# A change to a kernel

A Trainium2 kernel in raw Bass. Each change is traced through the code before it is run; then its result is given, and at the end why.

## The inputs

From the reference program:

~~~python
kernel_name = 'mk_gps_d1_gnn_r8_6ba634'
~~~

The reference program's inputs, by name, type and shape:

~~~text
x: float32 [6250, 256]
src: int32 [200000]
dst: int32 [200000]
L0_gnn_W_l: float32 [256, 256]
L0_gnn_b_l: float32 [256]
L0_gnn_W_r: float32 [256, 256]
L0_gnn_W_ln: float32 [256, 256]
L0_mix_w_qkv: float32 [256, 768]
L0_mix_b_qkv: float32 [768]
L0_mix_kln_g: float32 [32]
L0_mix_kln_b: float32 [32]
L0_mix_vln_g: float32 [32]
L0_mix_vln_b: float32 [32]
L0_mix_w1: float32 [256, 256]
L0_mix_b1: float32 [256]
L0_mix_w2: float32 [256, 256]
L0_mix_b2: float32 [256]
L0_ffn_Wr: float32 [256, 8]
L0_ffn_W1s: float32 [256, 1024]
L0_ffn_b1s: float32 [1024]
L0_ffn_W2s: float32 [1024, 256]
L0_ffn_b2s: float32 [256]
L0_ffn_W1p: float32 [8, 256, 1024]
L0_ffn_b1p: float32 [8, 1024]
L0_ffn_W2p: float32 [8, 1024, 256]
L0_ffn_b2p: float32 [8, 256]
~~~

## The kernel

This version passes the check below. Parts that the changes do not touch are left out, as marked.

~~~python
import concourse.bass as bass
from concourse import mybir
from contextlib import ExitStack
F32 = mybir.dt.float32
I16 = mybir.dt.int16
I32 = mybir.dt.int32
U32 = mybir.dt.uint32
ALU = mybir.AluOpType
ACT = mybir.ActivationFunctionType
AX = mybir.AxisListType.X
RMAX = bass.bass_isa.ReduceOp.max
IND = bass.IndirectOffsetOnAxis
ds = bass.ds
P = 128
NODES, D = 6250, 256
EDGES = 200000
NT = -(-NODES // P)
NP = NT * P
KD = D // P
U = 7
RING = 4
KT = 7
KI = -(-NT // KT)
NKV = NT
SLOT = ((0, 1), (2, 3), (4, 5), (6,))
# ... lines 26 to 31 stand in the diff
KF = F // P
E, TOPK = 8, 2
AHEAD = 2
PADROWS = NP + P
AREA = NP + P
SLOTS = E * AREA + P
BOTH = 2 * P
LAG = -(-(E * (BOTH - 1) + 1) // (TOPK * P))
PICK = LAG + 1
# ... lines 41 to 51 left out
RW = D + 2
Q = 4
WIN = P // Q
PARTS = [tuple(u for u in (2 * j, 2 * j + 1) if u < U) for j in range(Q)]
BEYOND = 64
def node_steps(eng, p_r, begin, step, plain, flush=None):
    touched = eng.alloc_register("touched")
    eng.reg_mov(p_r, 0)
    def both(edges):
        with eng.If_lt(p_r, 1):
            step(0, edges, second=False)
        with eng.Else():
            step(eng.snap(p_r, min_val=1, max_val=NT - 1), edges)
        eng.reg_add(p_r, p_r, 1)
    with eng.Fori(KI, NI) as it:
        edges = begin(it)
# ... lines 68 to 72 left out
    if flush is not None:
        flush()
    p = eng.snap(p_r, min_val=0, max_val=NT - 1)
    with eng.Fori(p, NT):
        both(None)
    step(NT, None, first=False)
class Word:
    def __init__(self, eng, row, most, name="word"):
        self.eng, self.row, self.most = eng, row, most
        self.word = eng.alloc_register(name)
    def look_up(self, it):
        self.eng.reg_mov(self.word, self.eng.value_load(self.row[:, ds(NI - it, 1)], min_val=0, max_val=self.most))
    def now(self):
        return self.eng.snap(self.word, min_val=0, max_val=self.most)
class Own:
    def __init__(self, eng, sem, ready):
        self.eng, self.sem, self.ready = eng, sem, ready
        self.done = eng.alloc_register("own_done")
        eng.reg_mov(self.done, 0)
    def mark(self, ins):
        ins.then_inc(self.sem, 1)
        self.eng.reg_add(self.done, self.done, 1)
# ... lines 95 to 97 left out
    def step(self, ins, constant_wait=False):
        ins.then_inc(self.sem, 1)
        self.eng.reg_add(self.done, self.done, 1)
# ... lines 101 to 103 left out
def gps_layer(nc, x, idx, dst, wl, bl, wr, wln, wkv, bkv, wq, bq, kvg, kvb, w1, b1, w2, b2, wrt,
# ... lines 105 to 107 left out
    with ctx:
        def sb(name, shape, dt=F32):
            return ctx.enter_context(nc.sbuf_tensor(name, shape, dt))
# ... lines 111 to 137 left out
        w1s_s = sb("w1s_s", [P, KD, F])
        b1s_s = sb("b1s_s", [P, KF])
        w2s_s = sb("w2s_s", [P, KF, D])
        b2s_s = sb("b2s_s", [P, D])
        rows4 = sb("rows4", [P, 4, D])
        xr_s, x2_s, xf_s, o_s = (rows4[:, i, :] for i in range(4))
        hmask_s, wq_s = rows4[:, 0:2, :], rows4[:, 2:4, :]
        m1_s = sb("m1_s", [P, KD, D])
        c1_s = sb("c1_s", [P, KD])
        region = sb("region", [P, NT * D + RING * U * RW])
        x_s = region[:, 0:NT * D].rearrange("p (t d) -> p t d", d=D)
# ... lines 149 to 158 stand in the diff
        b1p_s = region[:, at + E * D:at + E * (D + KF)].rearrange("p (e j) -> p e j", j=KF)
        assert at + E * (D + KF) <= NT * D
        late = sb("late", [P, NT * RW])
        agg_s = late[:, :].rearrange("p (t d) -> p t d", d=RW)
        dst_s = sb("dst_s", [P, (NG + 2) * U], I16)
        row_s = sb("row_s", [P, (NG + 2) * U], mybir.dt.uint8)
# ... lines 165 to 171 stand in the diff
        part_s = sb("part_s", [P, RW])
        NS = NG + 2
        span_s = sb("span_s", [1, 2 * NS], I32)
        word_s = sb("word_s", [1, 3, NI + 1], I32)
        hot_flat = onehot[:, :, :].rearrange("p a b -> p (a b)")
        tile_i = hot_flat[:, 0:2 * NS].bitcast(I32)
        node_i = hot_flat[:, 2 * NS:3 * NS].bitcast(I32)
        xg_s, yg_s, gb2_s = ([late[:, (2 * i + h) * RW:][:, 0:RW] for h in range(2)] for i in range(3))
        yg_s, gb2_s = ([a[:, 0:D] for a in b] for b in (yg_s, gb2_s))
        tick_s = [late[0:1, 6 * RW + h * KF:][:, 0:KF] for h in range(4)]
        pad_s = late[:, 7 * RW:8 * RW]
        stok_s = [sb(f"stok_s{h}", [P, 1], I32) for h in range(2)]
# ... lines 184 to 188 left out
        stok2_s = sb("stok2_s", [P, 2], I32)
        next2_s = sb("next2_s", [P, 2], I32)
        gate2_s = sb("gate2_s", [P, 2])
        pick_s = sb("pick_s", [1, 2], I32)
        pad_i = sb("pad_i", [1, E], I32)
# ... lines 194 to 198 left out
        dst32_s = flat[:, 0:(NG + 2) * U].bitcast(I32)
        rel_s = flat[:, 0:(NG + 2) * U]
# ... lines 201 to 206 left out
        list_rows = down_flat[0:1, 2 * Q * NS:2 * Q * NS + 4 * NI]
# ... lines 208 to 237 left out
        posi_s = sb("posi_s", [P, TOPK], I32)
# ... lines 239 to 242 left out
        tabi_s = late[0:1, tab_at + 4 * LIST:tab_at + 7 * LIST].bitcast(I32).rearrange("p (a b) -> p a b", b=LIST)
        bkv_s = act_s[0:1, :, :].rearrange("p a b -> p (a b)")
        nti_s = sb("nti_s", [1, 2, E], I32)
# ... lines 246 to 254 left out
                 p_h[0][:, :, :].rearrange("p a b -> p (a b)"), p_h[1][:, :, :].rearrange("p a b -> p (a b)"))[i % 4]
                for i in range(NT)]
        p_win, p_place = p_agg0[:, 0:RW], p_agg1[:, 0:RW]
        p_mix, p_gnn = (p_a[:, i:i + 2, :].rearrange("p a b -> p (a b)") for i in (0, 2))
        HALF = KF // 2
        up_bank = (p_h[0], p_h[1], p_a)
        h_wide = [up_bank[j // 2 % 3][:, j % 2 * 2:j % 2 * 2 + 2, :].rearrange("p a b -> p (a b)") for j in range(KF)]
        h_one = [p_h[j // HALF][:, j % HALF, :] for j in range(KF)]
# ... lines 263 to 269 stand in the diff
            pick taken rows rin rb dt dtc dh dgl dy dyg dw1 dw2
            bp w1p0 w1p1 w2p0 w2p1 pads tok0 tok1 bias0 bias1 xg0 xg1 yt ytc yh ygl yy yg0 yg1 scat""".split()
        S = {n: sem(f"s_{n}") for n in names}
        s_row = [sem(f"s_row{b}") for b in range(RING)]
        block = ctx.enter_context(nc.Block())
        def rows(ap, t, n=P):
            return ap[ds(t * n, n), :]
        def at_group(it, b):
            return it * -RING + (RING * NI + 1 - b)
# ... lines 279 to 288 left out
        for i, of in enumerate((kvg, kvb)):
            for r in range(P // HC):
                loads_late.append((kcol_s[r * HC:(r + 1) * HC, i:i + 1], of[0:1, 0:HC].rearrange("o d -> d o")))
        WLATE = 16 * len(loads_late)
        WTS = 16 * len(loads)
        @block.sync
        def _(sp):
            for c in range(NT // XCH):
                sp.dma_start(x_s[:, c * XCH:(c + 1) * XCH, :],
                             x[c * XCH * P:(c + 1) * XCH * P, :].rearrange("(t p) d -> p t d", p=P)
# ... lines 299 to 312 stand in the diff
            sp.dma_start(out[NP:NP + P // 2, :], zero_s[0:P // 2, :]).then_inc(S["ost"], 16)
            sp.wait_ge(S["xnst"], 16 * (NT // XCH))
            for to, of in loads_late:
                sp.dma_start(to, of).then_inc(S["wlate"], 16)
            sp.wait_ge(S["span"], 2)
# ... lines 318 to 326 stand in the diff
            e_r, o_r, picks = (sp.alloc_register(n) for n in ("expert", "first_row", "picks"))
            for r in (e_r, o_r, picks):
                sp.reg_mov(r, 0)
            unpicked, unpaired = sp.alloc_register("unpicked"), sp.alloc_register("unpaired")
            sp.reg_mov(unpicked, PICK - 1)
            sp.reg_mov(unpaired, FIRST - 1)
            def look_up_pick():
                sp.reg_add(picks, picks, 1)
# ... lines 335 to 338 left out
                sp.sem_inc(S["taken"], 1)
            def load_pair(p):
                e = sp.snap(e_r, min_val=0, max_val=E - 1)
                o = sp.snap(o_r, min_val=0, max_val=SLOTS - BOTH)
                d = sp.snap(picks, min_val=1, max_val=PAIRS)
# ... lines 344 to 347 left out
                sp.dma_start(rows2_s[:, :, :], slot_d[ds(o, BOTH), :].rearrange("(h p) w -> p h w", p=P)
                             ).then_inc(S["rows"], 16)
                sp.wait_ge(S["dh"], d * KF)
                sp.dma_start(w1p_s[0], w1p[ds(e, 1), :, :].squeeze(0).rearrange("(k p) f -> p k f", p=P)
                             ).then_inc(S["dw1"], 16)
                sp.wait_ge(S["dy"], d)
                sp.dma_start(w2p_s[0], w2p[ds(e, 1), :, :].squeeze(0).rearrange("(j p) d -> p j d", p=P)
                             ).then_inc(S["dw2"], 16)
            def step(p, edges, first=True, second=True):
# ... lines 357 to 360 left out
                    sp.dma_start(xnr_s[:, :], rows(xn_d, t)).then_inc(S["xnr"], 16)
                if edges is not None:
                    plain(edges)
                if second and first:
                    if not isinstance(p, int):
                        with sp.If_lt(unpicked, p_r):
                            look_up_pick()
                            load_pair(p)
# ... lines 369 to 382 stand in the diff
            p_r = sp.alloc_register("tile")
            node_steps(sp, p_r, lambda it: (it, word.now() >> RING), step, plain)
            flag, turned = sp.alloc_register("flag"), sp.alloc_register("turned")
            def load_weights(h, s):
                e = sp.value_load(tabi_s[0:1, 0, ds(s, 1)], min_val=0, max_val=E - 1)
                return (lambda: sp.dma_start(w1p_s[1 - h], w1p[ds(e, 1), :, :].squeeze(0).rearrange("(k p) f -> p k f", p=P)
                                             ).then_inc(S[f"w1p{h}"], 16),
                        lambda: sp.dma_start(w2p_s[1 - h], w2p[ds(e, 1), :, :].squeeze(0).rearrange("(j p) d -> p j d", p=P)
                                             ).then_inc(S[f"w2p{h}"], 16))
            def load_rows(h, s):
                o = sp.value_load(tabi_s[0:1, 1, ds(s, 1)], min_val=0, max_val=SLOTS - P)
                sp.dma_start(xg_s[h], slot_d[ds(o, P), :]).then_inc(S[f"xg{h}"], 16)
            sp.wait_ge(S["padi"], 1)
            for e in range(E):
                o = sp.value_load(pad_i[0:1, e:e + 1], min_val=0, max_val=SLOTS - P)
                sp.dma_start(slot_d[ds(o, P), :], pad_s).then_inc(S["pads"], 16)
# ... lines 399 to 412 left out
            with sp.Fori(0, STEPS // 2) as it:
                for h in range(2):
                    s = 2 * it + h
                    o = sp.value_load(tabi_s[0:1, 1, ds(s + AHEAD, 1)], min_val=0, max_val=SLOTS - P)
                    same = sp.value_load(tabi_s[0:1, 2, ds(s + AHEAD, 1)], min_val=0, max_val=1)
                    sp.reg_mov(turned, sp.snap(s + 1))
                    sp.wait_ge(S[f"tok{h}"], it + 1)
                    sp.wait_ge(S["yt"], turned)
                    sp.dma_start(xg_s[h], slot_d[ds(o, P), :]).then_inc(S[f"xg{h}"], 16)
# ... lines 422 to 438 left out
        def _(pool):
# ... lines 440 to 443 left out
                last = nc.gpsimd.memset(ring[b][:, :, D:RW], 1.0)
            last.then_inc(S["const"], 1)
            pool.wait_ge(S["const"], 3)
            for i in (2, 3):
                pool.dma_start(out[NP + i * P // 4:NP + (i + 1) * P // 4, :], zero_s[0:P // 4, :]
                               ).then_inc(S["scat"], 16)
                pool.dma_start(slot_d[SLOTS - P + i:SLOTS - P + i + 1, 0:D], zero_s[0:1, :]).then_inc(S["sc"], 16)
            pool.wait_ge(S["ext"], 1)
# ... lines 452 to 474 stand in the diff
                word.look_up(edges[0] + 1)
                plain(edges)
            def scatter_slots():
                pool.wait_ge(S["const"], 3)
                pool.wait_ge(S["pay"], turn)
                for k in range(TOPK):
                    pool.indirect_dma_start(out=slot_d, out_offset=IND(ap=posi_s[:, k:k + 1], axis=0),
                                            in_=xfp_s[:, k, :], in_offset=None).then_inc(S["sc"], 16)
            def add_pair(h):
# ... lines 484 to 487 left out
                pool.indirect_dma_start(out=out, out_offset=IND(ap=stok2_s[:, h:h + 1], axis=0),
                                        in_=yg2_s[:, h, :], in_offset=None, compute_op=ALU.add).then_inc(S["scat"], 16)
            def step(p, edges, first=True, second=True):
                if edges is not None:
                    word.look_up(edges[0] + 1)
                for b in range(RING):
                    if edges is not None:
                        gather_edges(b)
                    if b == 1 and second:
                        with pool.If_lt(unpaired, turn):
                            pool.reg_add(pairs, pairs, 1)
                            pool.reg_add(stored, stored, 16)
                            add_pair(0)
                    if b == 2 and second:
                        with pool.If_lt(one, turn):
                            scatter_slots()
# ... lines 504 to 511 stand in the diff
            one = pool.alloc_register("one")
            pool.reg_mov(one, 1)
            pool.wait_ge(S["span"], 2)
            word = Word(pool, word_s[0:1, 0, :], WIDE * NT - 1)
            word.look_up(KI)
            unpaired, pairs, pairs32, stored = (pool.alloc_register(n) for n in ("unpaired", "pairs", "pairs32", "stored"))
            pool.reg_mov(unpaired, FIRST)
            pool.reg_mov(pairs, 1)
            pool.reg_mov(pairs32, 32)
            pool.reg_mov(stored, 16 * (FIRST - 2))
            p_r = pool.alloc_register("tile")
            node_steps(pool, p_r, lambda it: (it, word.now() >> RING), step, next_edges)
            scatter_slots()
            pool.wait_ge(S["ost"], 16 * NT + 16)
            pool.reg_add(pairs, pairs, 1)
# ... lines 527 to 529 left out
            turn2 = pool.alloc_register("turn2")
            pool.reg_mov(turn2, 2)
            done16 = pool.alloc_register("done16")
            pool.reg_mov(done16, 32 * (PAIRS + 1))
            with pool.Fori(0, STEPS // 2) as it:
                for h in range(2):
# ... lines 536 to 538 left out
                    pool.indirect_dma_start(out=out, out_offset=IND(ap=stok_s[h][:, 0:1], axis=0),
                                            in_=yg_s[h][:, :], in_offset=None, compute_op=ALU.add
                                            ).then_inc(S["scat"], 16)
                    pool.reg_add(done16, done16, 16)
                pool.reg_add(turn2, turn2, 1)
            pool.wait_ge(S["scat"], 32 * (PAIRS + 1) + 16 * STEPS)
        @block.scalar
        def _(act):
# ... lines 547 to 562 left out
            def copy_xt_kv(m):
                act.wait_ge(S["kvt"], m + 1)
# ... lines 565 to 588 left out
            act.wait_ge(S["wlate"], WLATE)
            act.wait_ge(S["bqk"], 1)
            nc.scalar.activation(c_s[:, 0:2], p_h[1][:, 0, 0:2], ACT.Copy).then_inc(S["bqc"], 1)
            for n in ("tc", "relu", "g1"):
                act.sem_inc(S[n], 1)
            act.sem_inc(S["gl"], KF)
            act.sem_inc(S["xfp"], 1)
            pairs, unpaired = act.alloc_register("pairs"), act.alloc_register("unpaired")
            act.reg_mov(pairs, 0)
            act.reg_mov(unpaired, FIRST - 1)
            unturned = act.alloc_register("unturned")
            act.reg_mov(unturned, FIRST - 2)
            def pair(at, between):
                act.reg_add(pairs, pairs, 1)
                k = act.snap(pairs, min_val=1, max_val=PAIRS)
                act.wait_ge(S["rb"], k)
                for j in range(KF):
                    if j == at:
# ... lines 607 to 611 left out
            def copy_pair():
                act.wait_ge(S["dt"], act.snap(pairs, min_val=0, max_val=PAIRS - 1) + 2)
                nc.scalar.activation(xgt_s[:, :, :].rearrange("p k t -> p (k t)"), p_t[:, :, :].rearrange("p a b -> p (a b)"),
                                     ACT.Copy).then_inc(S["dtc"], 1)
            def step(p, edges, first=True, second=True):
# ... lines 617 to 665 left out
                if edges is not None:
                    word.look_up(edges[0] + 1)
# ... lines 668 to 676 left out
            word = Word(act, word_s[0:1, 0, :], WIDE * NT - 1)
            word.look_up(KI)
            p_r = act.alloc_register("tile")
            node_steps(act, p_r, lambda it: (it, word.now() >> RING), step, lambda edges: word.look_up(edges[0] + 1))
# ... lines 681 to 684 left out
            with act.Fori(0, STEPS // 2) as it:
# ... lines 686 to 696 left out
        def _(dve):
            V = nc.vector
            own = Own(dve, S["own_dve"], (S["const"], 3))
            for n in ("x2", "o", "pos", "pay", "rin", "taken", "dyg"):
                dve.sem_inc(S[n], 1)
            def layer_norm(c):
# ... lines 703 to 709 left out
                V.tensor_scalar(ve_s[:, 0:XCH], mv_s[:, :, 1:2].squeeze(2), EPS, None, ALU.add).then_inc(S["ve"], 1)
                dve.wait_ge(S["sd"], c + 1)
                own.step(V.reciprocal(rs_s[:, 0:XCH], sd_s[:, 0:XCH]))
                V.scalar_tensor_tensor(out=nb_s[:, :], in0=mv_s[:, :, 0:1].squeeze(2), scalar=-1.0, in1=rs_s[:, 0:XCH],
# ... lines 714 to 718 left out
            by_group = dst_s[:, :].rearrange("p (g u) -> p g u", u=U)
            paired, single = by_group[:, :, 0:U - 1].rearrange("p g (j r) -> p g j r", r=2), by_group[:, :, U - 1:U]
            def extents():
                dve.wait_ge(S["dstin"], 16)
                def pads_first(to):
                    V.tensor_copy(to[:, 0:2 * U], dst32_s[:, NG * U:])
                    return V.tensor_copy(to[:, 2 * U:], dst32_s[:, 0:NG * U])
# ... lines 726 to 746 left out
            dve.sem_inc(S["added"], 1)
            dve.sem_inc(S["part"], 1)
# ... lines 749 to 753 left out
            touch, other, word, spare_s = (list_rows[:, i * NI:(i + 1) * NI] for i in range(4))
            def group_of(row, b):
                return row[0:1, RING + 1 - b:][:, 0:RING * (NI - 1) + 1:RING]
# ... lines 757 to 760 left out
            while n < NI:
                V.tensor_tensor(other[:, n:NI], touch[:, n:NI], touch[:, 0:NI - n], ALU.max)
# ... lines 763 to 766 left out
            def pack(row, total, spare, terms):
                terms = [(group_of(source, b + shift), float(first * base ** b))
                         for source, shift, first, base in terms for b in range(RING)]
                for i, (part, factor) in enumerate(terms):
                    to = word_s[:, row, 1:] if i == len(terms) - 1 else spare
                    own.step(V.scalar_tensor_tensor(out=to, in0=part, scalar=factor, in1=total,
                                                    op0=ALU.mult, op1=ALU.add))
                    total, spare = spare, total
            own.step(V.tensor_copy(word, other))
            pack(0, word, spare_s, [(wide_f, 0, 1, 2)])
            own.step(V.tensor_scalar(word, other, float(WIDE), None, ALU.mult))
            pack(1, word, spare_s, [(wide_f, 1, 1, 2), (flag_s[0:1, :], 1, WIDE, 2)])
            own.step(V.memset(word, 0.0))
            pack(2, word, spare_s, [(span_s, 1, 1, 64)])
# ... lines 781 to 786 left out
            from_base = rel_s.rearrange("p (g u) -> p g u", u=U)
            V.tensor_tensor(from_base[:, :, 0:U - 1].rearrange("p g (j r) -> p g j r", r=2), paired,
                            span4_s[:, :, 0:Q - 1].unsqueeze(3).to_broadcast([P, NS, Q - 1, 2]), ALU.add)
            own.step(V.tensor_tensor(from_base[:, :, U - 1:U], single, span4_s[:, :, Q - 1:Q], ALU.add))
# ... lines 791 to 794 left out
            for j in range(Q):
                q = slice(j * WIN, (j + 1) * WIN)
                last = V.tensor_scalar(node_i[q, 0:NS], neg[q, :, j:j + 1].squeeze(2), -1.0, rcol_s[q, :],
# ... lines 798 to 801 left out
            dve.sem_inc(S["rel"], 1)
            xq = dve.alloc_register("extra_dve")
# ... lines 804 to 806 left out
            def hot(g, t):
                return V.scalar_tensor_tensor(out=onehot[:, :, :],
                                              in0=dst_s[:, ds(g * U, U)].unsqueeze(2).to_broadcast([P, U, P]),
                                              scalar=tcol_s[:, ds(t, 1)],
                                              in1=iota_s[:, :].unsqueeze(1).to_broadcast([P, U, P]),
                                              op0=ALU.subtract, op1=ALU.is_equal)
            def window(g, b):
                V.tensor_tensor(winhot[:, b % 2, :, :], row_s[:, ds(g * U, U)].unsqueeze(2).to_broadcast([P, U, WIN]),
                                iota_s[:, 0:WIN].unsqueeze(1).to_broadcast([P, U, WIN]), ALU.is_equal)
                V.tensor_scalar(placehot[:, b % 2, :], iota_s[:, :], node_s[:, ds(g, 1)], None, ALU.is_equal
                                ).then_inc(S["oneh"], 1)
            def add(t):
                a = agg_s[:, ds(t, 1), :]
                return V.tensor_tensor(a, a, p_place.unsqueeze(1), ALU.add)
            wide = dve.alloc_register("wide_dve")
            several = [dve.alloc_register(f"several{i}") for i in range(2)]
            last_r, tail_r, wide0 = (dve.alloc_register(n) for n in ("last_tile", "tail_tile", "wide_first"))
            word = Word(dve, word_s[0:1, 1, :], SEVERAL * NT - 1)
            tiles = Word(dve, word_s[0:1, 2, :], 64 ** RING - 1, "last_tiles")
            def look_up(it):
                word.look_up(it)
                tiles.look_up(it)
            def begin(it):
                bits = word.now()
                return it, bits >> (2 * RING), bits, tiles.now(), [dve.snap(last_r, min_val=0, max_val=NT - 1)]
            def extra(g, hi):
                lo = dve.value_load(span_s[0:1, ds(g + NS, 1)], min_val=0, max_val=NT - 1)
                with dve.Fori(lo, dve.snap(hi + 1)) as t:
                    t = dve.snap(t, min_val=0, max_val=NT - 1)
                    hot(g, t).then_inc(S["xoneh"], 1)
                    dve.wait_ge(S["const"], 3)
                    dve.wait_ge(S["xpass"], xq)
                    own.step(add(t))
                    dve.reg_add(xq, xq, 1)
            def state(edges, b):
                it, _, bits, tiles, last = edges
                dve.reg_mov(several[b % 2], (bits >> (RING + b - 1)) & 1)
                last.append(dve.snap((tiles >> (6 * (b - 1))) & 63).with_bounds(min_val=0, max_val=NT - 1))
# ... lines 845 to 853 left out
                with dve.If_eq(wide, 1):
                    extra(g, edges[4][b])
            def rest_later(edges):
                dve.reg_mov(wide0, (edges[2] >> (RING - 1)) & 1)
            def enter_edges(edges):
                finish(edges, -1)
                state(edges, 1)
                narrow(edges, 1)
# ... lines 862 to 871 stand in the diff
                g = RING * it + b
                mixed = at_group(it, b)
                def ready():
                    dve.wait_ge(S["const"], 3)
                    dve.wait_ge(S["placed"], g + 1)
                    dve.wait_ge(S["added"], g + 1)
                with dve.If_eq(several[b % 2], 0):
                    ready()
                    add(tile).then_inc(S["added"], 1)
                with dve.Else():
                    ready()
                    a = agg_s[:, ds(tile, 1), :].squeeze(1)
                    V.scalar_tensor_tensor(out=a, in0=p_place, scalar=upper_s[:, ds(mixed, 1)], in1=a,
                                           op0=ALU.mult, op1=ALU.add)
                    own.step(V.tensor_scalar(lower_s[:, 0:1], upper_s[:, ds(mixed, 1)], -1.0, 1.0, ALU.mult, ALU.add))
                    t = dve.snap(tile - 1).with_bounds(min_val=0, max_val=NT - 1)
                    a = agg_s[:, ds(t, 1), :].squeeze(1)
                    V.scalar_tensor_tensor(out=a, in0=p_place, scalar=lower_s[:, 0:1], in1=a,
                                           op0=ALU.mult, op1=ALU.add).then_inc(S["added"], 1)
# ... lines 891 to 916 left out
            dve.reg_mov(last_r, hi)
            extra(start, hi)
            dve.reg_mov(several[0], 0)
            window(start, 0)
            window(at_group(0, 1), 1)
            look_up(0)
            def kv_iteration(it):
                edges = begin(it)
# ... lines 925 to 930 stand in the diff
                            scale(m - 1)
                        squares(m)
                        if j == SLOT[b][0] and (it, b) != (KI - 1, RING - 1):
                            finish(edges, b)
                            if b == RING - 2:
                                look_up(it + 1)
                            if b < RING - 1:
                                state(edges, b + 2)
                            narrow(edges, b + 2)
# ... lines 940 to 945 stand in the diff
            scale(NT - 1)
            own.step(V.tensor_scalar(base_s[:, :], iota_s[:, 0:E], float(AREA), None, ALU.mult))
            pend, best, onef, cur, rows_f, was = (pickf_s[:, i, :] for i in range(6))
            own.step(V.tensor_copy(cur, base_s[0:1, :]), True)
            pairs, picks, e_next, e_now = (dve.alloc_register(n) for n in ("pairs", "picks", "expert_next", "expert_now"))
            unpicked, unpaired = dve.alloc_register("unpicked"), dve.alloc_register("unpaired")
            for r, v in ((pairs, 0), (picks, 0), (e_next, 0), (e_now, 0), (unpicked, PICK - 1), (unpaired, FIRST - 1)):
                dve.reg_mov(r, v)
            def pair_in():
                dve.reg_add(pairs, pairs, 1)
                dve.reg_mov(e_now, e_next)
                k = dve.snap(pairs, min_val=1, max_val=PAIRS)
                dve.wait_ge(S["const"], 3)
                dve.wait_ge(S["rows"], 16 * k)
                V.tensor_copy(next2_s[:, :], rows2_s[:, :, D:D + 1].squeeze(2).bitcast(I32))
                own.step(V.tensor_copy(gate2_s[:, :], rows2_s[:, :, D + 1:RW].squeeze(2)))
                dve.sem_inc(S["rin"], 1)
            def next_bias():
                e = dve.snap(e_next, min_val=0, max_val=E - 1)
                dve.wait_ge(S["const"], 3)
                dve.wait_ge(S["bp"], 32)
                V.tensor_copy(b1_h[0][:, :], b1p_s[:, ds(e, 1), :].squeeze(1)).then_inc(S["rb"], 1)
            def pick(p):
                dve.reg_add(picks, picks, 1)
                k = dve.snap(picks, min_val=1, max_val=PAIRS)
# ... lines 971 to 982 left out
                dve.sem_inc(S["pick"], 1)
                dve.reg_mov(e_next, dve.value_load(pick_s[0:1, 0:1], min_val=0, max_val=E - 1))
            def pair_out():
                k = dve.snap(pairs, min_val=1, max_val=PAIRS)
                e = dve.snap(e_now, min_val=0, max_val=E - 1)
# ... lines 988 to 991 left out
                for h in range(2):
                    i = V.tensor_tensor(yg2_s[:, h, :], p_y[:, h, :], b2p_s[:, ds(e, 1), :].squeeze(1), ALU.add)
                own.step(i)
                for h in range(2):
                    i = V.tensor_scalar(yg2_s[:, h, :], yg2_s[:, h, :], gate2_s[:, h:h + 1], None, ALU.mult)
                i.then_inc(S["dyg"], 1)
            gk, bk = kcol_s[:, 0:1], kcol_s[:, 1:2]
            blocks = [hmask_s[:, c, c * P:(c + 1) * P] for c in range(KD)]
            gv, bv = (v[:, HC:].unsqueeze(1).to_broadcast([P, P // HC, HC]) for v in (kvg_s, kvb_s))
            def by_head(a):
                return a.rearrange("p (h e) -> p h e", e=HC)
            dve.wait_ge(S["kvs"], NT + 1)
            for c in range(KD):
                last = V.tensor_tensor(sums_s[:, c, :], p_y[:, c, 0:P], blocks[c], ALU.mult)
            own.step(last)
            dve.sem_inc(S["kvc"], 1)
            own.step(V.tensor_reduce(kcol_s[:, 2:4], sums_s[:, 0:KD, :], AX, ALU.add))
            own.step(V.tensor_scalar(kcol_s[:, 2:4], kcol_s[:, 2:4], 1.0 / HC, -float(NODES), ALU.mult, ALU.add))
            own.step(V.tensor_scalar(kcol_s[:, 4:5], bk, float(NODES), None, ALU.mult))
            for c in range(KD):
                last = V.scalar_tensor_tensor(out=kcol_s[:, 2 + c:3 + c], in0=kcol_s[:, 2 + c:3 + c], scalar=gk,
                                              in1=kcol_s[:, 4:5], op0=ALU.mult, op1=ALU.add)
# ... lines 1014 to 1030 left out
            at = p_t[:, :, :].rearrange("p (c a) b -> p c (a b)", c=KD)
            dve.wait_ge(S["at"], 1)
            for c, a in enumerate((mean_s, t1_s)):
                o = 1 - c
                last = V.tensor_copy(a[:, o * P:(o + 1) * P], at[:, c, o * P:(o + 1) * P])
                last = V.tensor_tensor(a[:, c * P:(c + 1) * P], at[:, c, c * P:(c + 1) * P], id_s[:, :], ALU.add)
# ... lines 1037 to 1040 left out
            def mean(p, edges):
                t = at_tile(p)
                dve.wait_ge(S["added"], NG + 1 if edges is None else RING * edges[0] + 1)
                own.step(V.tensor_scalar(c_s[:, 0:1], agg_s[:, ds(t, 1), D:D + 1].squeeze(1), 1.0, None, ALU.max))
                own.step(V.reciprocal(c_s[:, 1:2], c_s[:, 0:1]))
                V.tensor_scalar(mean_s[:, :], agg_s[:, ds(t, 1), 0:D].squeeze(1), c_s[:, 1:2], None, ALU.mult
# ... lines 1047 to 1065 left out
            def payload(p):
# ... lines 1067 to 1071 left out
                V.tensor_scalar(xfp_s[:, :, D:D + 1].squeeze(2).bitcast(I32), tcol_s[:, NT:NT + 1].to_broadcast([P, TOPK]),
                                tcol_s[:, ds(p * -1 + NT, 1)], None, ALU.add)
# ... lines 1074 to 1103 left out
            def padding():
                own.step(V.memset(pad_s, 0.0))
                own.step(V.tensor_scalar(pad_s[:, D:D + 1].bitcast(I32), tcol_s[:, NT:NT + 1], float(NP), None, ALU.add))
# ... lines 1107 to 1135 left out
            def only(least, part):
                with dve.If_lt(least, p_r):
                    part()
            def closing_step():
# ... lines 1140 to 1147 left out
                dve.sem_inc(S["yg0"], 1)
                shared_out(NT, y_bank[1])
                dve.wait_ge(S["o"], NT + 1)
                dve.sem_inc(S["yg1"], 1)
            def late_step():
                p = dve.snap(p_r, min_val=0, max_val=NT - 1)
                mean(p, None)
                def routed():
                    p = dve.snap(p_r, min_val=1, max_val=NT - 1)
# ... lines 1157 to 1163 left out
                only(none, lambda: shared_out(dve.snap(p_r, min_val=1, max_val=NT - 1)))
                normalise(p)
                def paid():
                    p = dve.snap(p_r, min_val=1, max_val=NT - 1)
# ... lines 1168 to 1170 left out
                dve.reg_add(p_r, p_r, 1)
            def iteration(edges):
                def node(part):
                    with dve.If_lt(p_r, touched):
                        part(dve.snap(p_r, min_val=0, max_val=NT - 1))
                def follows(part):
                    def checked():
                        with dve.If_lt(p_r, touched):
                            part(dve.snap(p_r, min_val=1, max_val=NT - 1))
# ... lines 1180 to 1187 left out
                def finish_node(p):
                    gnn_mix(p)
                    only(none, lambda: shared_out(dve.snap(p_r, min_val=1, max_val=NT - 1)))
                    normalise(p)
                def pay(p):
                    only(unpicked, next_bias)
                    payload(p)
                dve.reg_mov(touched, edges[1])
                enter_edges(edges)
                node(enter)
                follows(choose)
                finish(edges, 0)
                state(edges, 2)
# ... lines 1201 to 1218 stand in the diff
                with dve.If_lt(p_r, touched):
                    dve.reg_add(p_r, p_r, 1)
            dve.sem_inc(S["ex"], 1)
# ... lines 1222 to 1227 stand in the diff
            with dve.Fori(dve.snap(p_r, min_val=0, max_val=NT - 1), NT):
                late_step()
            closing_step()
            def rows_in(h, s, n):
                dve.wait_ge(S["const"], 3)
                dve.wait_ge(S[f"xg{h}"], 16 * n)
                dve.wait_ge(S[f"yg{h}"], n)
                e = dve.value_load(tabi_s[0:1, 0, ds(s, 1)], min_val=0, max_val=E - 1)
                own.step(V.tensor_copy(gate_s[h][:, :], xg_s[h][:, D + 1:RW]), True)
                own.step(V.tensor_scalar(gb2_s[h], b2p_s[:, ds(e, 1), :].squeeze(1), gate_s[h][:, :], None, ALU.mult),
                         True)
                V.tensor_copy(b1_h[h][:, :], b1p_s[:, ds(e, 1), :].squeeze(1)).then_inc(S[f"bias{h}"], 1)
# ... lines 1240 to 1242 left out
            with dve.Fori(0, STEPS // 2) as it:
                for h in range(2):
# ... lines 1245 to 1248 left out
                    V.tensor_copy(stok_s[h][:, :], xg_s[h][:, D:D + 1].bitcast(I32)).then_inc(S[f"tok{h}"], 1)
# ... lines 1250 to 1254 left out
        def _(pe):
            mm = nc.tensor.matmul
            pe.sem_inc(S["pass_"], RING)
# ... lines 1258 to 1260 left out
            xq = pe.alloc_register("extra_pe")
            pe.reg_mov(xq, 1)
            wide = pe.alloc_register("wide_pe")
            def sums(b):
                for u in range(U):
                    m = mm(p_place, onehot[:, u, :], ring[b][:, u, :], start=u == 0, stop=u == U - 1)
# ... lines 1267 to 1274 left out
            word = Word(pe, word_s[0:1, 0, :], WIDE * NT - 1)
            def begin(it):
                bits = word.now()
                return it, bits >> RING, bits
            def aggregate(edges, b):
# ... lines 1280 to 1282 left out
                pe.wait_ge(s_row[b], 16 * U * (it + 1))
                with pe.If_eq(wide, 1):
                    hi = pe.value_load(span_s[0:1, ds(at_group(it, b), 1)], min_val=0, max_val=NT - 1)
                    lo = pe.value_load(span_s[0:1, ds(at_group(it, b) + NS, 1)], min_val=0, max_val=NT - 1)
                    with pe.Fori(lo, pe.snap(hi + 1)):
                        pe.wait_ge(S["const"], 3)
                        pe.wait_ge(S["added"], g + 1)
                        pe.wait_ge(S["xoneh"], xq)
                        sums(b).then_inc(S["xpass"], 1)
                        pe.reg_add(xq, xq, 1)
                pe.wait_ge(S["oneh"], g + 1)
                pe.wait_ge(S["part"], g + 1)
                window_sums(b).then_inc(S["pass_"], 1)
                if b == 0:
                    word.look_up(it + 1)
            def place(edges, b):
                g = RING * edges[0] + b
                pe.wait_ge(S["part"], g + 2)
                pe.wait_ge(S["added"], g + 1)
                mm(p_place, placehot[:, b % 2, :], part_s[:, :], start=True, stop=True).then_inc(S["placed"], 1)
            def transpose(to, of):
                return nc.tensor.transpose(to, of, id_s[:, :])
            def turn_x(m):
# ... lines 1306 to 1309 left out
                t.then_inc(S["kvt"], 1)
# ... lines 1311 to 1329 left out
            def kv_iteration(it):
                edges = begin(it)
                for b in range(RING):
                    aggregate(edges, b)
                    for j in SLOT[b]:
# ... lines 1335 to 1342 left out
                        if j == SLOT[b][0] and (it, b) != (KI - 1, RING - 1):
                            place(edges, b)
            word.look_up(0)
            turn_x(0)
            for it in range(KI):
# ... lines 1348 to 1361 left out
            m.then_inc(S["at"], 1)
# ... lines 1363 to 1366 left out
            at = (mean_s, t1_s)
            for c in range(KD):
                for k in range(KD):
                    mm(p_h[0][:, 2 * c:2 * c + 2, :].rearrange("p a b -> p (a b)"), at[k][:, c * P:(c + 1) * P], w1_s[:, k, :],
# ... lines 1371 to 1377 left out
            for n in ("mix2", "y", "dt", "dy"):
                pe.sem_inc(S[n], 1)
            pe.sem_inc(S["h"], KF)
            pe.sem_inc(S["dh"], KF)
            pairs, unpaired = pe.alloc_register("pairs"), pe.alloc_register("unpaired")
            pe.reg_mov(pairs, 0)
            pe.reg_mov(unpaired, FIRST - 1)
            unturned = pe.alloc_register("unturned")
            pe.reg_mov(unturned, FIRST - 2)
            pe.wait_ge(S["c1"], 1)
            pe.wait_ge(S["wup"], 32)
# ... lines 1389 to 1445 left out
            def pair_no():
                return pe.snap(pairs, min_val=0, max_val=PAIRS - 1)
# ... lines 1448 to 1454 left out
            def pair_up(p, j):
# ... lines 1456 to 1463 left out
                for c in range(KD):
                    m = mm(h_wide[j], w1p_s[0][:, c, j * P:(j + 1) * P], xgt_s[:, c, :],
                           start=c == 0, stop=c == KD - 1)
                m.then_inc(S["dh"], 1)
            def pair_down(p, j):
# ... lines 1469 to 1473 left out
                for h in range(2):
                    m = mm(p_y[:, h, :], hid2_s[:, j, h * P:(h + 1) * P], w2p_s[0][:, j, :],
# ... lines 1476 to 1478 left out
            def step(p, edges, first=True, second=True):
                def sum_group(b):
                    if edges is not None:
# ... lines 1482 to 1499 left out
                def second_half():
# ... lines 1501 to 1504 left out
                    pe.reg_add(pairs, pairs, 1)
# ... lines 1506 to 1535 left out
                if not first:
                    pe.wait_ge(S["added"], NG + 1)
# ... lines 1538 to 1540 left out
                if second:
                    pe.wait_ge(S["o"], p)
                    pe.wait_ge(S["dyg"], pe.snap(pairs, min_val=0, max_val=PAIRS) + 1)
# ... lines 1544 to 1568 left out
            p_r = pe.alloc_register("tile")
            node_steps(pe, p_r, begin, step, plain, lambda: place((NI,), -1))
# ... lines 1571 to 1575 left out
            def up(s, h, j):
                for k in range(KD):
                    m = mm(h_one[j], w1p_s[1 - h][:, k, j * P:(j + 1) * P], yxt_s[h][:, k, :],
# ... lines 1579 to 1587 left out
            with pe.Fori(0, STEPS // 2) as it:
                for h in range(2):
# ... lines 1590 to 1595 left out
                    for j in range(KF):
# ... lines 1597 to 1601 left out
                        m = mm(y_bank[h], hid_s[:, j, :], w2p_s[1 - h][:, j, :],
# ... lines 1603 to 1608 left out
def kernel(**inputs):
    import numpy as np
    import concourse.bacc as bacc
    from concourse.bass_utils import run_bass_kernel_spmd as run
    v = {k: np.asarray(a) for k, a in inputs.items()}
    def by_rows(w):
        return w.reshape(w.shape[0] // P, P, -1).transpose(1, 0, 2)
    def column(b):
        return b.reshape(-1, P).T
    def wide(b):
        return np.broadcast_to(b.reshape(1, -1), (P, b.size))
    qkv = v["L0_mix_w_qkv"].reshape(D, HEADS, 3, HC)
# ... lines 1621 to 1627 stand in the diff
    slot0 = np.zeros((SLOTS, 2), np.int32)
# ... lines 1629 to 1635 stand in the diff
        "wkv": by_rows(np.concatenate([qkv[:, :, 1].reshape(D, D), qkv[:, :, 2].reshape(D, D)], 1)),
        "bkv": np.concatenate([bqkv[:, 1].reshape(1, D), bqkv[:, 2].reshape(1, D)], 1),
        "wq": by_rows(qkv[:, :, 0].reshape(D, D).T), "bq": column(bqkv[:, 0].reshape(D)),
        "kvg": wide(np.concatenate([v["L0_mix_kln_g"], v["L0_mix_vln_g"]])),
        "kvb": wide(np.concatenate([v["L0_mix_kln_b"], v["L0_mix_vln_b"]])),
        "w1": by_rows(v["L0_mix_w1"]), "b1": column(v["L0_mix_b1"]),
        "w2": by_rows(v["L0_mix_w2"]), "b2": wide(v["L0_mix_b2"]),
        "wrt": by_rows(v["L0_ffn_Wr"]),
        "w1s": by_rows(v["L0_ffn_W1s"]), "b1s": column(v["L0_ffn_b1s"]),
        "w2s": by_rows(v["L0_ffn_W2s"]), "b2s": wide(v["L0_ffn_b2s"]),
        "w1p": v["L0_ffn_W1p"], "b1p": v["L0_ffn_b1p"].reshape(E, KF, P).transpose(0, 2, 1),
        "w2p": v["L0_ffn_W2p"], "b2p": v["L0_ffn_b2p"],
        "ident": np.eye(P, dtype=np.float32),
        "triu": np.triu(np.ones((P, P), np.float32), 1),
        "valid": (np.arange(NKV * P).reshape(NKV, P).T < NODES).astype(np.float32),
        "iota": np.broadcast_to(np.arange(P, dtype=np.float32), (P, P)),
        "tcol": np.concatenate([np.broadcast_to(P * np.arange(NT, dtype=np.float32), (P, NT)),
                                np.arange(P, dtype=np.float32)[:, None]], 1),
        "eoff": np.broadcast_to(NP * np.arange(E, dtype=np.float32), (P, E)),
        "hmask": by_rows(np.kron(np.eye(HEADS, dtype=np.float32), np.ones((HC, HC), np.float32))),
# ... lines 1656 to 1659 left out
    for name in ["x", "idx", "dst"] + _WEIGHTS + _CONSTS:
        arr = np.ascontiguousarray(a[name])
# ... lines 1662 to 1667 left out
~~~

## The check

Each version is built for the chip and then run in the instruction-level simulator with its race detector on. The run must end, and the outputs must be finite and agree with the reference within bounds. A version can fail by a data race, a semaphore race, a deadlock, NaN or inf, wrong values, a read of memory that it has not written, or a refusal by the build. The simulator fills memory that was never written with NaN and refuses most reads of bytes that still belong to an earlier tile. The race detector takes semaphore waits and drains, with what follows from them, as order. Queue order serves between TensorE's matmuls and transposes, except in the row-tile case below; on another engine it does not order a compute instruction's write after an earlier compute instruction's read, whatever the distance. It also counts as data races, when nothing orders them, two engines on one PSUM bank and 32-partition quadrant, reads included; two matmuls from different row tiles of one tiling mode into one bank and quadrant; and two Pool instructions in which different Q7 cores both read or both write the same 16 partitions, the cores being counted from each operand's start partition. A wait on an engine's compute instruction covers its earlier compute instructions. Most reads of SBUF or PSUM bytes last written under another tensor's name are refused, padding included.

## Change 1, to the kernel above

~~~diff
--- before.py
+++ after.py
@@ -26,6 +26,9 @@
 assert KI * KT == NT
 NI = -(-EDGES // (P * U * RING))
 NG = NI * RING
+TURN = RING * U
+SOON = KI * TURN
+LATER = (NI - KI) * TURN
 HEADS, HC = 8, 32
 NH2 = 2 * HEADS
 F = 1024
@@ -149,10 +152,11 @@
         ring = [region[:, NT * D + b * U * RW:][:, 0:U * RW].rearrange("p (u d) -> p u d", d=RW) for b in range(RING)]
         at = 0
         w1p_s, w2p_s = [], []
-        for h in range(2):
-            w1p_s.append(region[:, at:at + KD * F].rearrange("p (k f) -> p k f", f=F))
-            w2p_s.append(region[:, at + KD * F:at + 2 * KD * F].rearrange("p (j d) -> p j d", d=D))
+        for h in (1, 0):
+            w1p_s.insert(0, region[:, at:at + KD * F].rearrange("p (k f) -> p k f", f=F))
+            w2p_s.insert(0, region[:, at + KD * F:at + 2 * KD * F].rearrange("p (j d) -> p j d", d=D))
             at += 2 * KD * F
+        later_s = w1p_s[1].rearrange("p k f -> p (k f)")[:, 0:LATER].bitcast(I32)
         hid2_s = region[:, at:at + 2 * F].rearrange("p (j t) -> p j t", t=BOTH)
         at += 2 * F
         b2p_s = region[:, at:at + E * D].rearrange("p (e d) -> p e d", d=D)
@@ -165,7 +169,8 @@
         node_s = sb("node_s", [P, NG + 2])
         upper_s = sb("upper_s", [P, NG + 2])
         lower_s = sb("lower_s", [P, 2])
-        idx_s = [sb(f"idx_s{b}", [P, U], I32) for b in range(RING)]
+        idx_s = sb("idx_s", [P, RING, U], I32)
+        soon_s = sb("soon_s", [P, SOON], I32)
         onehot = sb("onehot", [P, U, P])
         winhot = sb("winhot", [P, 2, U, WIN])
         placehot = sb("placehot", [P, 2, P])
@@ -263,7 +268,7 @@
         y_bank = (p_y[:, 0, :], p_agg1[:, 0:D])
         WIDE, SEVERAL = 2 ** RING, 4 ** RING
         names = """wts wlate const dstin xin0 xin1 xin2 xin3 xin4 xin5 xin6 xn nrm xna xnst aggz ext extr span own_dve
-            idx0 idx1 idx2 idx3 oneh pass_ part placed added xoneh xpass rel wup
+            idxin soon later idx oneh pass_ part placed added xoneh xpass rel wup
             wk wkc kvt kvtc proj kvn sq ssq ve sd kvp kvs kvc kvcs kvm at atc bqk bqc m1 c1
             xr xnr mean tm tc sage mix1 relu g1 mix2 x2 ve2 sd2 xf xfp txf xfc lg h gl y o ost
             mx ex sel cnt pos pay sc padi tab
@@ -299,14 +304,8 @@
                              ).then_inc(S[f"xin{c}"], 16)
                 if c == EXT_AT:
                     sp.dma_start(dst32_s, dst).then_inc(S["dstin"], 16)
-            def load_idx(b, rev):
-                sp.dma_start(idx_s[b][:, :], idx[ds(RING * rev + (RING - 1 - b), 1), :, :].squeeze(0)
-                             ).then_inc(S[f"idx{b}"], 16)
-            def next_idx(b, it, rev):
-                sp.wait_ge(s_row[b], 16 * U * (it + 1))
-                load_idx(b, rev)
-            for b in range(RING):
-                load_idx(b, NI - 1)
+            sp.dma_start(idx_s[:, :, :].rearrange("p b u -> p (b u)"), idx[:, 0:TURN]).then_inc(S["idxin"], 16)
+            sp.dma_start(soon_s[:, :], idx[:, TURN:TURN + SOON]).then_inc(S["soon"], 16)
             for to, of in loads:
                 sp.dma_start(to, of).then_inc(S["wts"], 16)
             sp.wait_ge(S["const"], 3)
@@ -318,9 +317,8 @@
             sp.wait_ge(S["rel"], 1)
             sp.dma_start(w1s_s[:, :, :], w1s).then_inc(S["wup"], 16)
             sp.dma_start(w2s_s[:, :, :], w2s).then_inc(S["wup"], 16)
-            with sp.Fori(0, KI) as it:
-                for b in range(RING):
-                    next_idx(b, it, it * -1 + (NI - 2))
+            sp.wait_ge(S["kvt"], KD * F // D)
+            sp.dma_start(later_s, idx[:, TURN + SOON:]).then_inc(S["later"], 16)
             sp.wait_ge(S["kvt"], NT)
             sp.dma_start(b1p_s, b1p.rearrange("e p j -> p e j")).then_inc(S["bp"], 16)
             sp.dma_start(b2p_s, b2p.unsqueeze(0).to_broadcast([P, E, D])).then_inc(S["bp"], 16)
@@ -369,14 +367,8 @@
                 if second and first:
                     sp.wait_ge(S["o"], p + 1)
                     sp.dma_start(rows(out, done), o_s[:, :]).then_inc(S["ost"], 16)
-            rev_r = sp.alloc_register("next_rows")
             def plain(edges):
-                rev = edges[0] * -1 + (NI - 1)
-                sp.reg_mov(rev_r, sp.snap(rev - ((rev + 63) >> 6)))
-                for b in range(RING):
-                    next_idx(b, edges[0], sp.snap(rev_r, min_val=0, max_val=NI - 1))
-                    if b == 0:
-                        word.look_up(edges[0] + 1)
+                word.look_up(edges[0] + 1)
             sp.wait_ge(S["c1"], 1)
             word = Word(sp, word_s[0:1, 0, :], WIDE * NT - 1)
             word.look_up(KI)
@@ -452,23 +444,22 @@
             nc.gpsimd.partition_all_reduce(extr_s[:, :], ext_s[:, :], P, RMAX).then_inc(S["extr"], 1)
             pool.wait_ge(S["xnst"], 16 * (NT // XCH))
             turn = pool.alloc_register("turn")
-            turn16 = pool.alloc_register("turn16")
             group = pool.alloc_register("group")
             pool.reg_mov(group, 2)
-            pool.reg_mov(turn16, 16)
+            pool.sem_inc(S["idx"], RING + 1)
+            pool.wait_ge(S["idxin"], 16)
             def gather_edges(b):
                 pool.wait_ge(S["const"], 3)
-                pool.wait_ge(S[f"idx{b}"], turn16)
+                pool.wait_ge(S["idx"], group)
                 pool.wait_ge(S["pass_"], group)
                 for u in range(U):
                     pool.indirect_dma_start(
                         out=ring[b][:, u, 0:D], out_offset=None, in_=xn_d,
-                        in_offset=IND(ap=idx_s[b][:, u:u + 1], axis=0)).then_inc(s_row[b], 16)
+                        in_offset=IND(ap=idx_s[:, b, u:u + 1], axis=0)).then_inc(s_row[b], 16)
                 pool.reg_add(group, group, 1)
             def plain(edges):
                 for b in range(RING):
                     gather_edges(b)
-                pool.reg_add(turn16, turn16, 16)
             with pool.Fori(0, KI) as it:
                 plain((it,))
             def next_edges(edges):
@@ -504,8 +495,6 @@
                         with pool.If_lt(unpaired, turn):
                             add_pair(1)
                             pool.reg_add(pairs32, pairs32, 32)
-                if edges is not None:
-                    pool.reg_add(turn16, turn16, 16)
                 pool.reg_add(turn, turn, 1)
             pool.wait_ge(S["sc"], 32)
             pool.reg_mov(turn, 0)
@@ -862,10 +851,13 @@
                 with dve.If_eq(wide0, 1):
                     extra(at_group(edges[0], 0), edges[4][0])
                 keep_part(edges, 0)
+                next_rows(later_s, edges[0] * TURN - KI * TURN, 0)
             def keep_part(edges, b):
                 dve.wait_ge(S["const"], 3)
                 dve.wait_ge(S["pass_"], RING * edges[0] + b + RING + 1)
                 V.tensor_copy(part_s[:, :], p_win).then_inc(S["part"], 1)
+            def next_rows(table, at, b):
+                V.tensor_copy(idx_s[:, b, :], table[:, ds(at + b * U, U)]).then_inc(S["idx"], 1)
             def finish(edges, b):
                 it, _, bits, tiles, last = edges
                 tile = last[b] if b >= 0 else dve.snap(tail_r, min_val=0, max_val=NT - 1)
@@ -925,6 +917,7 @@
                 state(edges, 1)
                 for b in range(RING):
                     keep_part(edges, b)
+                    next_rows(soon_s, it * TURN, b)
                     for j in SLOT[b]:
                         m = KT * it + j
                         if m:
@@ -940,6 +933,7 @@
                     if (it, b) != (KI - 1, RING - 1):
                         prepare_rest(edges, b + 1)
                 rest_later(edges)
+            dve.wait_ge(S["soon"], 16)
             null_weights()
             for it in range(KI):
                 kv_iteration(it)
@@ -1201,18 +1195,21 @@
                 narrow(edges, 2)
                 prepare_rest(edges, 1)
                 keep_part(edges, 1)
+                next_rows(later_s, edges[0] * TURN - KI * TURN, 1)
                 follows(place)
                 finish(edges, 1)
                 state(edges, 3)
                 narrow(edges, 3)
                 prepare_rest(edges, 2)
                 keep_part(edges, 2)
+                next_rows(later_s, edges[0] * TURN - KI * TURN, 2)
                 finish(edges, 2)
                 look_up(edges[0] + 1)
                 state(edges, 4)
                 narrow(edges, 4)
                 prepare_rest(edges, 3)
                 keep_part(edges, 3)
+                next_rows(later_s, edges[0] * TURN - KI * TURN, 3)
                 rest_later(edges)
                 node(finish_node)
                 follows(pay)
@@ -1222,6 +1219,7 @@
             p_r, touched, none = (dve.alloc_register(n) for n in ("tile", "touched", "none"))
             dve.reg_mov(p_r, 0)
             dve.reg_mov(none, 0)
+            dve.wait_ge(S["later"], 16)
             with dve.Fori(KI, NI) as it:
                 iteration(begin(it))
             finish((NI, None, None, None, ()), -1)
@@ -1621,7 +1619,7 @@
     bqkv = v["L0_mix_b_qkv"].reshape(HEADS, 3, HC)
     x = np.zeros((NP, D), np.float32)
     x[:NODES] = v["x"]
-    src = np.zeros((NG + RING) * U * P, np.int32)
+    src = np.zeros(NG * U * P, np.int32)
     src[:EDGES] = v["src"]
     dst = np.full((NG + 2) * U * P, NP - 1, np.int32)
     dst[:EDGES] = v["dst"]
@@ -1629,7 +1627,7 @@
     slot0[:, 0] = NP + np.arange(SLOTS) % P
     a = {
         "x": x,
-        "idx": src.reshape(NG + RING, U, P).transpose(0, 2, 1),
+        "idx": np.concatenate([src.reshape(NI, RING, U, P)[::-1, ::-1].reshape(NG * U, P).T, src[0:TURN * P].reshape(TURN, P).T], 1),
         "dst": dst.reshape((NG + 2) * U, P).T,
         "wl": by_rows(v["L0_gnn_W_l"].T), "bl": column(v["L0_gnn_b_l"]),
         "wr": by_rows(v["L0_gnn_W_r"].T), "wln": by_rows(v["L0_gnn_W_ln"].T),
~~~

### Trace

1. The hunks, in order.
   - Constants TURN, SOON and LATER.
   - `region`: the order of `w1p_s`/`w2p_s` swaps, and a view `later_s` appears over `w1p_s[1]`.
   - `idx_s` becomes one `[P, RING, U]` tensor, and `soon_s` is new.
   - Semaphores: idx0..idx3 go; idxin, soon, later and idx come.
   - SP: `load_idx`/`next_idx` go, two early loads come, and one load into `later_s` waits on kvt. `plain` keeps only the word look-up.
   - Pool: `turn16` goes, an `idx` wait comes.
   - DVE: `next_rows` follows each `keep_part`, with waits on soon and later.
   - Host: `src` shrinks and `idx` is laid out by partition.

2. Sizes. NT = 49, KI = 7 and NI = ceil(200000/3584) = 56, so NG = 224. TURN = 28, SOON = 196, LATER = 49*28 = 1372. The host table has 1568 + 28 = 1596 columns, and 28 + 196 + 1372 = 1596. The three loads cover it exactly.

3. Does each column hold the row that the old load fetched? The old load for turn it and buffer b took group `RING*rev + (RING-1-b)` with rev = 55 - it. The new host line reverses both NI and RING axes and keeps U, so column 28*it + 7*b + u is that same group.
   - Turn 0 is columns 0:28.
   - In kv turn it, `next_rows(soon_s, it * TURN, b)` supplies turn it+1: it = 0 takes columns 28..55, and it = 6 takes soon columns 168..195, which is turn 7.
   - In the dynamic loop, it = 7 gives offset 0, absolute column 224 = 8*28, turn 8. it = 30 gives 644, absolute 868 = 31*28. it = 55 gives 1344, and with b = 3 it ends at 1344+21+7 = 1372, the last column. Those last 28 are the appended filler; no gather uses turn 56.

   The values and bounds agree.

4. The region swap. h = 1 now takes columns 0:4096 and h = 0 takes 4096:8192. `hid2_s` still starts at 8192 and `b2p_s` at 10240, and 10240 + 8*(256+8) = 12352 is below 12544. `later_s` takes columns 0:1372 of `w1p_s[1]` (2048 wide), which are x tiles 0..5.

5. Can the load into `later_s` overwrite x that is still wanted? SP waits `S["kvt"], KD * F // D` = 8. `turn_x(m)` increments kvt once after its transposes, and ACT waits `m + 1` for tile m, so 8 means tiles 0..7 have been read by TensorE. The store of x_s to xn_d is covered by SP's earlier `wait_ge(S["xnst"], 16 * (NT // XCH))`. That store follows the normalising writes. The body of `turn_x` is partly left out, but the count of NT used for the weights fixes its meaning. This closes on the kvt wait.

6. Can anything overwrite `later_s` before DVE has read it? During the node loop `load_pair` writes `w1p_s[0]` and `w2p_s[0]`, now columns 4096:8192, outside the table. Before the swap these would have hit it. `load_weights(0, s)` writes `w1p_s[1]`, but its expert comes from `value_load(tabi_s...)`. That table aliases `late`, the aggregate storage, and it needs the counts of every tile, so it follows the DVE edge loop. `load_pair` itself runs after SP's wait for kvt at NT, so tiles 16..31 under `w1p_s[0]` are free. The lines that wait for the table are left out; the data dependence is what the printed lines show.

7. Pool's counts. `sem_inc(S["idx"], RING + 1)` makes 5, and `group` starts at 2. Gathers 0..3 wait for 2, 3, 4, 5 and pass, the bytes being covered by `wait_ge(S["idxin"], 16)`. Gather 4 waits for 6, which needs `next_rows` of group 0. In general gather g waits for g+2, and after `next_rows` of group g-4 the count is 5 + (g-3) = g+2. At g = 223 the wait is 225, met by group 219. DVE ends at 5 + 224 = 229 with nobody waiting. No off-by-one is found.

8. Might DVE's increments meet Pool's early waits, a semaphore race? DVE's first `next_rows` follows `keep_part`, which waits pass_ >= 5. TensorE starts pass_ at 4 and adds one after waiting on `s_row[0]` >= 112, that is, after Pool's seven gathers. Pool's own addition and its gather 0 wait come earlier still. By induction the increment for group g follows the gather of group g and meets only the wait of gather g+4. All later increments come from one engine. Closed.

9. Is `idx_s[:, b, :]` overwritten while a gather reads it? `next_rows(..., b)` sits after `keep_part(edges, b)`, waiting pass_ >= 4*it+b+5, and TensorE incremented that after `s_row[b]` >= 16*U*(it+1). The Trainium skill's DMA page says only the full count means that all of a DMA's data has landed. Each of the seven gathers adds 16, and no further gather to that b can start before `next_rows`, so 112*(it+1) is full. Offsets have been consumed. The same chain orders DVE's write after the idxin load and after its own previous write.

10. Deadlock? Gather 4 also waits pass_ >= 6, group 1, whose gather has no dependence on group 4. The wait right before DVE's `next_rows` for g is that of `keep_part`, on pass_ for g. `soon` is issued before any SP wait on kvt. `later` needs kvt at 8, reached when tile 7 is turned in the static kv phase, and DVE waits for it only after all kv iterations, so there is no cycle. SP no longer waits for gathers there, so fewer edges exist.

11. What went with the removed SP waits on `s_row`? They also held SP back. SP's following loads of b1p and b2p wait kvt at NT, row loads are behind `c1`, and the pair loads have dh and dy waits. None writes `ring`. Some guards of row buffers (357 to 360, 344 to 347) are left out; the printed loads carry semaphores of their own. In `plain`, the look-up for it = 55 reads column NI-56 = 0 of `word_s`, in range as before.

12. Operand legality. The copy is int32 SBUF to int32 SBUF, `[P, 7]` to `[P, 7]`, and values stay below 6250, far under the 2^24 that the Trainium skill gives as exact on VectorE. Starts are 4-byte aligned. A dynamic slice on a bitcast view also occurs for `tabi_s`. Expressions of the form register*constant+constant are already used. DVE register pressure from the four offsets cannot be counted from the printed lines.

13. Space and reads. `soon_s` adds 784 bytes per partition and `idx_s` stays at 112. The growth is small and the total cannot be formed. `soon_s` is fully written and DVE waits for 16. `later_s` is written and read under `region`, with `wait_ge(S["later"], 16)` before the loop. Four semaphores replace four.

14. Forecast. No fault is found. The riskiest access is the DMA into `later_s` over x tiles, closed by the kvt wait of 8 at its start, and by the swap putting the pair weights elsewhere until the table exists. Residual risk is in unseen guards and in space. The version should pass.

Verdict before the run: it passes the check (chance of passing: 87 in 100).

### Result

The version failed with a data race.

~~~text
RaceCondition: Single-core race (core 0)
READ(rows4) without proper synchronization with prior op WRITE(rows4) that updates s_wlate to 288, but this READ only waited on s_wlate >= 0. The prior op is SDMA packets on HWDGE queue of SP (qSPDynamicHW) engines 0,1,2,3,4,5,6,7,8,9,10,11,12,13,14,15 (#34 on engine 0).
Prior Instruction I-88 :  SP DMACopy out=[dt.float32@rows4_set:[[1024, 128], [1, 512]]] in=[dt.float32@in_hmask_set:[[512, 128], [1, 512]]] queue=qSPDynamicHW mode=Copy oob_is_err=True cce_op=AluOpType.bypass single_packet=False ant_dge_precooked=True  update:S[s_wlate]+=16
Current Instruction I-6204 : DVE TensorTensor wait:S[s_kvs]>=50 out=[dt.float32@work_set:[[2048, 128], [1, 128]]] in=[dt.float32@p_y_set:[[512, 128], [1, 128]], dt.float32@rows4_set:[[1024, 128], [1, 128]]] op=AluOpType.mult 
~~~

## Trying a fix

The message sets the SP load of `hmask` into `rows4`, whose update takes `s_wlate` to 288, against the DVE multiply by `blocks[c]`. That multiply waits for `s_kvs` at 50, which is `NT + 1`, and has waited for `s_wlate` at 0 only. In the old code the per-turn index loads followed `loads_late` on SP's queue, over the 128 partitions. Their completion writes land after each engine's earlier writes; Pool waited for them, and the order reached DVE through `s_row` and `pass_`. Removing `next_idx` from SP's KV loop cut that chain: `idxin` and `soon` are issued before `loads_late`, and DVE waits for `later` only after this read. A repair can give DVE the full `WLATE` here; that also covers its following reads of `kvg_s`, `kvb_s` and `kcol_s`. Moving the `later` wait up would restore the order only by accident of the queue.

~~~diff
--- before.py
+++ after.py
@@ -995,4 +995,5 @@
             def by_head(a):
                 return a.rearrange("p (h e) -> p h e", e=HC)
+            dve.wait_ge(S["wlate"], WLATE)
             dve.wait_ge(S["kvs"], NT + 1)
             for c in range(KD):
~~~

`WLATE` is the total of all late loads, so the mask and the other late constants have landed before DVE reads them. SP issues these loads before it waits for `span`, so the new wait adds no cycle, and no space is needed. The risk is a second reader, in left-out lines of TensorE or in the node loop, that also rested on the completion of the removed index loads; the first message could hide it. Chance of passing: 77 in 100.

The patched version passed the check.

The run confirms that the wait for `WLATE` closes the race and that no later one remains on the paths it executed; nothing was run on a chip. It cures the fault and keeps the whole change. What it gives up is slight: DVE waits for all the late loads, not the mask alone. That `kvg_s` and `kvb_s` are filled by `loads_late` was a guess at left-out lines; only the `kcol_s` loads are printed there. Moving the `later` wait above this read would also have given a real order, by the rule in the next section, but one that rests on the loads' issue order.

## Why change 1 failed

The Trainium skill's DMA page supplies the rule: a semaphore increment lands only after every earlier write from that SDMA engine, and a 128-partition copy uses all 16. So Pool's wait on `S[f"idx{b}"], turn16`, at 32 from the second turn, also vouched for the late loads issued before those index loads, and nothing else printed did so for DVE before this read.

On a chip the order is missing too, so stale mask bytes are possible, though the early issue may hide it (not run).

The trace in hindsight. Step 11 asked what went with the removed SP block but listed only the waits that held SP back and the buffers its later loads write. Step 10 recorded "fewer edges exist" as harmless for deadlock and did not ask which edges had been protecting a read. Step 7 recounted the new `idx` values without asking what the old `S[f"idx{b}"]` wait had proved about earlier loads on SP's queue. Step 14 was wrong to find no fault and to leave the remaining risk to unseen guards and space: the order was lost with printed lines.

Step 8 says that the increment for group g meets only the wait of gather g+4. It is ordered after gather g only, so it can land while Pool is still at the `idx` wait of gather g+1, g+2 or g+3. It is safe there because it comes after the increments that those waits count, so the step's conclusion stands.

The printed code gave the lead: `for to, of in loads_late` stands before the removed `Fori(0, KI)` loads, and `hmask_s` lies in `rows4`. The visible `wlate` wait is on ACT, just before `bqc`, with no printed link to `kvs`.

Step 6 also gave `w1p_s[0]` tiles 16..31. It spans columns 4096:6144, tiles 16 to 23; `w2p_s[0]` holds 24 to 31. That slip does not alter its finding.

To carry over. When a change removes or moves earlier DMA loads whose semaphore another engine awaited, list every earlier load on the same queue, and check that each reader of those is still ordered, by its own wait or through a chain of other engines' waits, after the full count of their own semaphore or of a later load on that same queue that spans the same SDMA engines.
